# A change to a kernel

A Trainium2 kernel in raw Bass. Each change is traced through the code before it is run; then its result is given, and at the end why.

## The inputs

From the reference program:

~~~python
kernel_name = 'mk_cond_resid_d2_seqx_r2_80887e'
_drawn_inputs = setup_inputs
def setup_inputs(seed: int=0):
    np.random.seed(seed)
    _w = jnp.asarray
    def _rec_inputs():
        import jax
        import jax.numpy as jnp
        _rk = jax.random.key(seed)
        x = 0.5 + 0.2887 * jax.random.normal(jax.random.fold_in(_rk, 1), (2, 2048, 512), jnp.float32)
        _lenS = 2048 - jax.random.randint(jax.random.fold_in(_rk, 7), (2,), 0, max(1, 2048 // 4) + 1, jnp.int32)
        _lenS2 = 2048 - jax.random.randint(jax.random.fold_in(_rk, 8), (2,), 0, max(1, 2048 // 4) + 1, jnp.int32)
        condB_zX = jax.random.uniform(jax.random.fold_in(_rk, 11), (2,), jnp.float32, 0.0, 0.983423)
        condB_zY = jax.random.uniform(jax.random.fold_in(_rk, 12), (2,), jnp.float32, 0.0, 0.979075)
        condB_zR = jax.random.uniform(jax.random.fold_in(_rk, 13), (2,), jnp.float32, 0.0, 0.9968)
        itok_B_0_2 = jax.random.randint(jax.random.fold_in(_rk, 14), (2,), 0, 3, jnp.int32)
        return (x, condB_zX, condB_zY, condB_zR, itok_B_0_2)
    x, condB_zX, condB_zY, condB_zR, itok_B_0_2 = _rec_inputs()
    def _L0_cond_setup():
        import jax, jax.numpy as jnp
        import numpy as np
        key = jax.random.key(seed)
        k1, k2, k3, k4 = jax.random.split(key, 4)
        B, H, W = (64, 512, 512)
        return {'y': jax.random.uniform(k1, (B, H, W), dtype=jnp.float32), 'zX': jax.random.uniform(k2, (B, 1), dtype=jnp.float32), 'zY': jax.random.uniform(k3, (B, 1), dtype=jnp.float32), 'zR': jax.random.uniform(k4, (B, 1), dtype=jnp.float32), 'dx': 1, 'dy': 1}
    _L0_cond_all = _L0_cond_setup()
    _L0_cond_in = {k: v for k, v in _L0_cond_all.items() if k in ()}
    del _L0_cond_all
    def _L1_cond_setup():
        import jax, jax.numpy as jnp
        import numpy as np
        NEG_INF = -1e+30
        key = jax.random.key(seed)
        k1, k2, k3, k4, k5 = jax.random.split(key, 5)
        B, S, D, A = (16, 512, 512, 128)
        hidden = jax.random.normal(k1, (B, S, D), dtype=jnp.float32)
        W1 = jax.random.normal(k2, (D, A), dtype=jnp.float32) / np.sqrt(D)
        b1 = jax.random.normal(k3, (A,), dtype=jnp.float32) * 0.01
        v = jax.random.normal(k4, (A,), dtype=jnp.float32) / np.sqrt(A)
        prompt_type_ids = jax.random.randint(k5, (B,), 0, 3, dtype=jnp.int32)
        return {'hidden': hidden, 'W1': W1, 'b1': b1, 'v': v, 'prompt_type_ids': prompt_type_ids}
    _L1_cond_all = _L1_cond_setup()
    _L1_cond_in = {k: v for k, v in _L1_cond_all.items() if k in ('W1', 'b1', 'v')}
    del _L1_cond_all
    return {'x': x, 'condB_zX': condB_zX, 'condB_zY': condB_zY, 'condB_zR': condB_zR, 'itok_B_0_2': itok_B_0_2, 'L1_cond_W1': _L1_cond_in['W1'], 'L1_cond_b1': _L1_cond_in['b1'], 'L1_cond_v': _L1_cond_in['v']}
def setup_inputs(seed=0):
    import zlib
    import numpy as np
    out = dict(_drawn_inputs(seed))
    spreads = {}
    factors = {}
    for name, (base, spread) in spreads.items():
        noise = np.random.default_rng([zlib.crc32(name.encode()), seed]).standard_normal(out[name].shape)
        drawn = base * np.exp(spread * noise) if base else spread * noise
        out[name] = jnp.asarray(drawn.astype(out[name].dtype))
    for name, factor in factors.items():
        out[name] = (out[name] * factor).astype(out[name].dtype)
    return out
~~~

## The kernel

This version passes the check below. Parts that the changes do not touch are left out, as marked.

~~~python
from contextlib import ExitStack
import concourse.bass as bass
from concourse import mybir
NB = 2
S = 2048
D = 512
A = 128
P = 128
DC = D // P
R = P - 2
KG = 8
GB = 4
FULL = 2 * KG
REST = S - FULL * R
HALF = P // 2
PAIRS = NB * KG + 1
LAST = NB * FULL
TILES = LAST + 1
BIG = 1.0e30
V_MAX = 20.0
# ... lines 21 to 29 stand in the diff
    ctx = ExitStack()
    with ctx:
        def sb(name, shape, dt=f32):
            return ctx.enter_context(nc.sbuf_tensor(name, shape, dt))
        def pb(name, shape):
            return ctx.enter_context(nc.psum_tensor(name, shape, f32))
        def sem(name):
            return ctx.enter_context(nc.semaphore(name))
        X1 = sb("X1", [P, TILES, D])
        xin = sb("xin", [P, XS, 2, D])
        xs = sb("xs", [P, 2, 2, D])
        lr = sb("lr", [P, 3, 2, D])
        sq = sb("sq", [P, 3, 2, D])
        x1T = sb("x1T", [P, 2, DC, GB * P])
        outs = sb("outs", [P, OS, D])
        hT = sb("hT", [A, GB * P])
        hTz = sb("hTz", [A, P])
        M4 = sb("M4", [P, 2, GB, P])
        Mz = sb("Mz", [P, P])
        ident = sb("ident", [P, P])
        offd = sb("offd", [P, P])
        tri = sb("tri", [P, 3, P])
        maskT = sb("maskT", [P, 2, P])
        triC = sb("triC", [P, 2, P])
        onesC = sb("onesC", [P, 3, P])
# ... lines 55 to 62 stand in the diff
        nzR = sb("nzR", [P, 3])
        one = sb("one", [P, 1])
        spare = sb("spare", [P, 1])
        cnti = sb("cnti", [P, FULL + 2], i32)
        cnt = sb("cnt", [P, FULL + 2])
# ... lines 68 to 74 stand in the diff
        pen = sb("pen", [P, 3, NB])
# ... lines 76 to 82 stand in the diff
        w1 = x1T[:, 0, :, :].rearrange("p c t -> p (c t)")
        w2 = x1T[:, 1, :, :].rearrange("p c t -> p (c t)")
        wgt = lr[:, 0:2, :, :].rearrange("p a b d -> p (a b d)")
        den = sq[:, 0:2, :, :].rearrange("p a b d -> p (a b d)")
# ... lines 87 to 89 left out
        mF = sb("mF", [P, R + FULL * R])
        mB = sb("mB", [P, S + 1])
# ... lines 92 to 106 stand in the diff
        s_msk = sem("s_msk")
        s_pool = sem("s_pool")
        s_tri = sem("s_tri")
        s_vabs = sem("s_vabs")
        s_v1 = sem("s_v1")
        s_bia = sem("s_bia")
        s_fast = sem("s_fast")
        s_xs = sem("s_xs")
# ... lines 115 to 120 stand in the diff
        s_nz = sem("s_nz")
        s_T = sem("s_T")
        s_xT = sem("s_xT")
        s_h = sem("s_h")
        s_hT = sem("s_hT")
        s_hz = sem("s_hz")
        s_hzT = sem("s_hzT")
# ... lines 128 to 130 left out
        s_cs = sem("s_cs")
        s_L = sem("s_L")
        s_lc = sem("s_lc")
# ... lines 134 to 139 stand in the diff
        s_dve = sem("s_dve")
        s_dg = [sem(f"s_dg{n}") for n in range(NB)]
        s_arg = [sem(f"s_arg{n}") for n in range(NB)]
        s_exp = [sem(f"s_exp{n}") for n in range(NB)]
        s_nat = [sem(f"s_nat{n}") for n in range(NB)]
        s_gst = [sem(f"s_gst{n}") for n in range(NB)]
        block = ctx.enter_context(nc.Block())
        def tiles_of(p):
            return (2 * p,) if p == PAIRS - 1 else (2 * p, 2 * p + 1)
        def kind(p):
            return 2 if p == PAIRS - 1 else p % 2
        def group(k):
            return tuple(range(GB * k, GB * k + GB))
        def in_order(j):
            return LAST if j == LAST else GB * (j // GB) + ORDER[j % GB]
# ... lines 155 to 162 stand in the diff
            return 3 if p < NB and h == 0 else 1
        def loaded(p, h):
            return 16 * sum(loads_of(q, h) for q in range(p % XS, p + 1, XS))
# ... lines 166 to 168 left out
        def _(sp):
            def load(p):
                to = xin[:, p % XS, :, :]
                if p >= XS:
# ... lines 173 to 178 stand in the diff
                        sp.dma_start(to[at:at + REST + 1, 0, :], x[n, S - REST - 1:S, :]).then_inc(s_x[p % XS][0], 16)
                        sp.dma_start(to[at + REST + 1:at + REST + 2, 0, :], x[n, S - 2:S - 1, :]).then_inc(s_x[p % XS][0], 16)
                    return
                for h, i in enumerate(tiles_of(p)):
                    n, r = place(i)
                    if r == 0:
                        sp.dma_start(to[2:P, h, :], x[n, 1:P - 1, :]).then_inc(s_x[p % XS][h], 16)
                        sp.dma_start(to[0:1, h, :], x[n, 1:2, :]).then_inc(s_x[p % XS][h], 16)
                        sp.dma_start(to[1:2, h, :], x[n, 0:1, :]).then_inc(s_x[p % XS][h], 16)
                    else:
                        sp.dma_start(to[:, h, :], x[n, r - 1:r - 1 + P, :]).then_inc(s_x[p % XS][h], 16)
            def store(j):
                i = in_order(j)
                src = outs[:, j % OS, :]
                sp.wait_ge(s_o, j + 1)
                if i == LAST:
                    for n in range(NB):
                        at = HALF * n + 1
                        sp.dma_start(out[n, S - REST:S, :], src[at:at + REST, :]).then_inc(s_store[j % OS], 16)
# ... lines 198 to 213 stand in the diff
        def x_there(eng, p, h):
# ... lines 215 to 251 stand in the diff
                act.wait_ge(s_T, i + 1)
# ... lines 253 to 269 stand in the diff
                if k == 0:
                    act.wait_ge(s_bia, 2)
                nc.scalar.activation(e[:, i:i + GB], sps[:, i:i + GB], ACT.Exp,
                                     bias=bia[:, 0:1], scale=scl[:, 0:1]).then_inc(s_e, 1)
            def exp_last():
                act.wait_ge(s_s, KG)
                nc.scalar.activation(e[:, LAST:TILES], sps[:, LAST:TILES], ACT.Exp,
                                     bias=bia[:, 1:2], scale=scl[:, 1:2]).then_inc(s_e, 1)
            def weights(k):
                act.wait_ge(s_e, k + 1)
                if k >= 2:
                    act.wait_ge(s_U, GB * (k - 1))
                if k == 0:
                    act.wait_ge(s_msk, 1)
                for m in range(GB):
                    i = in_order(GB * k + m)
                    nc.scalar.activation(M4[:, k % 2, i - GB * k, :], maskT[:, 0, :], ACT.Copy, scale=e[:, i:i + 1]).then_inc(s_M, 1)
# ... lines 287 to 310 stand in the diff
                        keep_x1T(i)
# ... lines 312 to 326 stand in the diff
                        act.wait_ge(s_arg[n], 2)
                        nc.scalar.activation(w, w, ACT.Exp).then_inc(s_exp[n], 1)
                    for q in range(OS):
                        act.wait_ge(s_store[q], stored(q))
# ... lines 331 to 344 stand in the diff
            def link(ins):
                seq[0] += 1
                ins.then_inc(s_pool, 1)
                pool.wait_ge(s_pool, seq[0])
            def left_right(p):
# ... lines 350 to 356 stand in the diff
            def add_square(p):
# ... lines 358 to 402 stand in the diff
            def chain(s):
                seq = [0]
                def link(ins):
                    seq[0] += 1
                    ins.then_inc(s, 1)
                    dve.wait_ge(s, seq[0])
# ... lines 409 to 465 stand in the diff
                link(vec.tensor_scalar(t[:, 2, :], t[:, 2, :], -1.0, 1.0, ALU.mult, ALU.add))
                for k, flag in enumerate((1, 0, 2)):
                    link(vec.tensor_scalar(allow[:, k, :], t[:, flag, :], -1.0, 1.0, ALU.mult, ALU.add))
                link(vec.tensor_scalar(pen[:, :, :], allow[:, :, :], BIG, -BIG, ALU.mult, ALU.add))
                link(vec.tensor_tensor(cslope[:, :], t[:, 0, :], t[:, 1, :], ALU.subtract))
                link(vec.tensor_scalar(cbase[:, :], t[:, 1, :], float(S + 1), None, ALU.mult))
# ... lines 472 to 497 stand in the diff
                vec.tensor_tensor(sps[:, LN + i:LN + i + GB].rearrange("p (n h) -> p n h", n=NB),
                                  sps[:, LC + i:LC + i + GB].rearrange("p (n h) -> p n h", n=NB), count, ALU.mult).then_inc(s_lc, 1)
                dve.wait_ge(s_lc, k + 1)
                vec.reciprocal(fac[:, i:i + GB], sps[:, LN + i:LN + i + GB]).then_inc(s_f, 1)
            def factors_last():
                dve.wait_ge(s_Lz, 1)
                vec.tensor_tensor(sps[:, LN + LAST:LN + TILES], sps[:, LC + LAST:LC + TILES], cnt[:, FULL:FULL + 1], ALU.mult).then_inc(s_lc, 1)
                dve.wait_ge(s_lc, KG + 1)
                vec.reciprocal(fac[:, LAST:TILES], sps[:, LN + LAST:LN + TILES]).then_inc(s_f, 1)
            def output(j):
                i = in_order(j)
                dve.wait_ge(s_U, j + 1)
# ... lines 510 to 550 stand in the diff
                def turned(to, full, rest):
                    for h in range(2):
                        lk(vec.transpose(tb[:, :, :], full(h)))
                        for q in range(4):
                            a, b = (1 if q == 0 else 0), (31 if q == 3 else 32)
                            for c in range(4):
                                at = R * h + 32 * q + a - 1
                                cols = to[32 * c:32 * c + 32, 0:FULL * R].rearrange("p (k r) -> p k r", r=2 * R)
# ... lines 559 to 611 left out
                for c in range(DC):
# ... lines 613 to 637 left out
                    for q in range(4):
                        for b in range(2):
                            at = HALF * n + 32 * b
                            lk(vec.tensor_copy(natm[at:at + 32, 32 * q:32 * q + 32], tbm[32 * q:32 * q + 32, 32 * b:32 * b + 32]))
                    half = slice(HALF * n, HALF * (n + 1))
# ... lines 643 to 660 stand in the diff
                    x_there(pe, p, h)
                    last = mm(xps[:, h, :], tri[:, n, :], xin[:, p % XS, h, :], start=True, stop=True)
                last.then_inc(s_A, 1)
            def turn(i):
                pe.wait_ge(s_ev, i // 2 + 1)
# ... lines 666 to 679 stand in the diff
            def w1_last():
                pe.wait_ge(s_xT, TILES)
                pe.wait_ge(s_ev, PAIRS)
                for c in range(DC):
                    last = mm(xps[:, 0, 0:P], W1s[:, c, :], x1T[:, KG % 2, c, 0:P], start=(c == 0), stop=(c == DC - 1))
                last.then_inc(s_hz, 1)
            def scores(k):
# ... lines 687 to 697 stand in the diff
                to = sps[:, LC + i:LC + i + GB]
                pe.wait_ge(s_e, KG + 1 if k == KG - 1 else k + 1)
                pe.wait_ge(s_msk, 1)
                pe.wait_ge(s_cs, 2 * k + 2)
                mm(to, triC[:, 0, :], e[:, i:i + GB], start=True, stop=False)
                mm(to, onesC[:, 0, :], cs[:, :, 2 * k:2 * k + 2], start=False, stop=True).then_inc(s_L, 1)
            def lengths_last():
                to = sps[:, LC + LAST:LC + TILES]
                pe.wait_ge(s_cs, 2 * KG + 1)
                mm(to, triC[:, 1, :], e[:, LAST:TILES], start=True, stop=False)
                mm(to, onesC[:, 1, :], cs[:, 0, FULL:FULL + 1], start=False, stop=False)
                mm(to, onesC[:, 2, :], cs[:, 1, FULL:FULL + 1], start=False, stop=True).then_inc(s_Lz, 1)
# ... lines 710 to 746 stand in the diff
                if k >= 1:
                    pooled(j)
                    pooled(j + 1)
                scores(k)
# ... lines 751 to 766 stand in the diff
_INS = ["x", "condB_zX", "condB_zY", "condB_zR", "itok_B_0_2", "L1_cond_W1", "L1_cond_b1", "L1_cond_v"]
# ... lines 768 to 781 left out
~~~

## The check

Each version is built for the chip and then run in the instruction-level simulator with its race detector on. The run must end, and the outputs must be finite and agree with the reference within bounds. A version can fail by a data race, a semaphore race, a deadlock, NaN or inf, wrong values, a read of memory that it has not written, or a refusal by the build. The simulator fills memory that was never written with NaN and refuses most reads of bytes that still belong to an earlier tile.

## Change 1, to the kernel above

~~~diff
--- before.py
+++ after.py
@@ -21,9 +21,8 @@
 CLAMP = 80.0
 XS = 4
 OS = 6
-WARM = 17
+WARM = 6
 ORDER = (0, 2, 1, 3)
-FILL = 8
 def build(nc, x, zX, zY, zR, itok, W1, b1, v, out):
     f32, i32 = mybir.dt.float32, mybir.dt.int32
     ALU, ACT = mybir.AluOpType, mybir.ActivationFunctionType
@@ -55,8 +54,8 @@
         scl = sb("scl", [P, 2])
         bia = sb("bia", [P, 2])
         W1s = sb("W1s", [P, DC, A])
-        b1s = sb("b1s", [A, 1])
-        vs = sb("vs", [A, 1])
+        vb = sb("vb", [A, 2])
+        zrow = sb("zrow", [1, 3, NB])
         vabs = sb("vabs", [A, 1])
         z = sb("z", [P, 3, 3])
         cdia = sb("cdia", [P, 3])
@@ -68,7 +67,8 @@
         e = sb("e", [P, TILES])
         cs = sb("cs", [P, NB, FULL + 1])
         fac = sb("fac", [P, TILES])
-        ti = sb("ti", [P, NB], i32)
+        ti = sb("ti", [1, NB], i32)
+        tfrow = sb("tfrow", [1, NB])
         tf = sb("tf", [P, NB])
         t = sb("t", [P, 3, NB])
         allow = sb("allow", [P, 3, NB])
@@ -76,7 +76,7 @@
         cslope = sb("cslope", [P, NB])
         cbase = sb("cbase", [P, NB])
         fast = sb("fast", [P, NB])
-        fasti = sb("fasti", [P, NB], i32)
+        fasti = sb("fasti", [P, 1], i32)
         srow = xin[:, 0:2, :, :].rearrange("p a b d -> p (a b d)")
         w0 = xin[:, 2:4, :, :].rearrange("p a b d -> p (a b d)")
         XT = xs[:, :, :, :].rearrange("p a b d -> p (a b d)")
@@ -92,15 +92,26 @@
         nat = outs[:, 0:4, :].rearrange("p (h a) (k d) -> p h (a k) d", h=2, d=P)
         natm = outs[:, 4, 0:P]
         xps = pb("xps", [P, 2, D])
-        tps = [pb(f"tps{k}", [P, D]) for k in range(2)]
-        U = [pb(f"U{k}", [P, D]) for k in range(2)]
+        tps = pb("tps", [P, 2, D])
+        U = pb("U", [P, 2, D])
         hps = pb("hps", [P, D])
         sps = pb("sps", [P, D])
         LC, LN = 64, 128
+        unit = hTz[0:1, :]
+        rows = M4[0:1, 1, 0:2, :]
+        zall, col, total, tall = sps[:, 256:262], sps[:, 262:264], sps[:, 264:265], sps[:, 266:268]
         s_x = [[sem(f"s_x_slot{k}_{h}") for h in range(2)] for k in range(XS)]
         s_small = sem("s_small")
         s_ti = sem("s_ti")
         s_w = sem("s_w")
+        s_rows = sem("s_rows")
+        s_zall = sem("s_zall")
+        s_col = sem("s_col")
+        s_vb = sem("s_vb")
+        s_tf = sem("s_tf")
+        s_set = sem("s_set")
+        s_z = sem("s_z")
+        s_cnt = sem("s_cnt")
         s_one = sem("s_one")
         s_con = sem("s_con")
         s_pat = sem("s_pat")
@@ -115,6 +126,7 @@
         s_sq = sem("s_sq")
         s_lr = sem("s_lr")
         s_A = sem("s_A")
+        s_st0 = sem("s_st0")
         s_ev = sem("s_ev")
         s_loc = sem("s_loc")
         s_xq = sem("s_xq")
@@ -134,6 +146,7 @@
         s_Lz = sem("s_Lz")
         s_f = sem("s_f")
         s_c = sem("s_c")
+        s_cz = sem("s_cz")
         s_U = sem("s_U")
         s_o = sem("s_o")
         s_store = [sem(f"s_store{k}") for k in range(OS)]
@@ -155,8 +168,16 @@
         def place(i):
             k, b = divmod(i, GB)
             return b // 2, R * (2 * k + b % 2)
-        def small(eng, k, zz):
-            eng.dma_start(z[:, k, 0:NB], zz.rearrange("(a n) -> a n", a=1).to_broadcast([P, NB])).then_inc(s_small, 16)
+        def bank(j):
+            if j < LAST - 2:
+                return U[:, j % 2, :]
+            return tps[:, 0, :] if j == LAST else xps[:, j % 2, :]
+        def carried(j):
+            i = in_order(j)
+            n, r = place(i)
+            if r == R * (FULL - 1):
+                return HALF * n, LAST
+            return 0, i + 1 if i % 2 == 0 else i + GB - 1
         def loads_of(p, h):
             if p == PAIRS - 1:
                 return 4 if h == 0 else 0
@@ -173,6 +194,8 @@
                     sp.wait_ge(s_sq, p - XS + 1)
                     sp.wait_ge(s_xs, p - XS + 1)
                     sp.wait_ge(s_A, p - XS + 1)
+                    if p == XS:
+                        sp.wait_ge(s_st0, 1)
                 if p == PAIRS - 1:
                     for n in range(NB):
                         at = HALF * n
@@ -198,16 +221,24 @@
                 else:
                     n, r = place(i)
                     sp.dma_start(out[n, r:r + R, :], src[1:R + 1, :]).then_inc(s_store[j % OS], 16)
-            for p in range(2 * XS):
+            load(0)
+            load(1)
+            sp.dma_start(W1s[:, :, :], W1.rearrange("(c p) a -> p c a", p=P)).then_inc(s_w, 16)
+            sp.dma_start(rows[:, 0, :], v.rearrange("(o a) -> o a", o=1)).then_inc(s_rows, 16)
+            sp.dma_start(rows[:, 1, :], b1.rearrange("(o a) -> o a", o=1)).then_inc(s_rows, 16)
+            sp.dma_start(ti[:, :], itok.rearrange("(o n) -> o n", o=1)).then_inc(s_ti, 16)
+            for p in range(2, 2 * XS - 1):
                 load(p)
-            for k in range(KG + 1):
+            for k in range(KG):
                 j = GB * (k - 1)
                 for h in range(2):
-                    if 2 * k + 2 * XS + h < PAIRS:
-                        load(2 * k + 2 * XS + h)
+                    if 2 * k + 2 * XS - 1 + h < PAIRS:
+                        load(2 * k + 2 * XS - 1 + h)
                     if k >= 1:
                         store(j + 2 * h)
                         store(j + 2 * h + 1)
+            for j in range(GB * (KG - 1), LAST):
+                store(j)
             store(LAST)
             for q in range(OS):
                 sp.wait_ge(s_store[q], stored(q))
@@ -215,37 +246,33 @@
             eng.wait_ge(s_x[p % XS][h], loaded(p, h))
         @block.scalar
         def _(act):
-            small(act, 0, zX)
-            small(act, 1, zY)
-            small(act, 2, zR)
-            act.dma_start(W1s[:, :, :], W1.rearrange("(c p) a -> p c a", p=P)).then_inc(s_w, 16)
-            act.dma_start(b1s[:, :], b1.rearrange("(p a) -> p a", a=1)).then_inc(s_w, 16)
-            act.dma_start(vs[:, :], v.rearrange("(p a) -> p a", a=1)).then_inc(s_w, 16)
-            act.dma_start(ti[:, :], itok.rearrange("(a n) -> a n", a=1).to_broadcast([P, NB])).then_inc(s_ti, 16)
+            for q, zz in enumerate((zX, zY, zR)):
+                act.dma_start(zrow[:, q, :], zz.rearrange("(o n) -> o n", o=1)).then_inc(s_small, 16)
             act.wait_ge(s_one, 1)
             nc.scalar.activation(spare[:, :], one[:, :], ACT.Exp)
             def x_scaled(p):
-                w = len(tiles_of(p))
+                w, n = len(tiles_of(p)), kind(p)
                 for h in range(w):
                     x_there(act, p, h)
-                if p >= 2:
-                    act.wait_ge(s_lr, p - 1)
-                if p == PAIRS - 1:
-                    act.wait_ge(s_tri, 3)
-                else:
-                    act.wait_ge(s_small, 48)
-                nc.scalar.activation(xs[:, p % 2, 0:w, :], xin[:, p % XS, 0:w, :], ACT.Copy,
-                                     scale=z[:, 0, kind(p):kind(p) + 1]).then_inc(s_xs, 1)
+                if p >= 3:
+                    act.wait_ge(s_lr, p - 2)
+                act.wait_ge(s_z, 1)
+                to = tps[:, :, :] if p == 0 else xs[:, p % 2, 0:w, :]
+                nc.scalar.activation(to, xin[:, p % XS, 0:w, :], ACT.Copy, scale=z[:, 0, n:n + 1]).then_inc(s_xs, 1)
             def x_squared(p):
                 w = len(tiles_of(p))
-                if p >= 3:
-                    act.wait_ge(s_loc, p - 2)
-                nc.scalar.activation(sq[:, p % 3, 0:w, :], xin[:, p % XS, 0:w, :], ACT.Square).then_inc(s_xq, 1)
-                act.wait_ge(s_xq, p + 1)
-                if p == 0:
-                    act.wait_ge(s_nz, 1)
-                nc.scalar.activation(sq[:, p % 3, 0:w, :], sq[:, p % 3, 0:w, :], ACT.Copy,
-                                     scale=nzR[:, kind(p):kind(p) + 1]).then_inc(s_sq, 1)
+                if p == 3:
+                    act.wait_ge(s_st0, 1)
+                if p >= 4:
+                    act.wait_ge(s_loc, p - 3)
+                to = sq[:, p % 3, 0:w, :]
+                nc.scalar.activation(to, xin[:, p % XS, 0:w, :], ACT.Square).then_inc(s_sq if p == 0 else s_xq, 1)
+            def square_scaled(p):
+                w, n = len(tiles_of(p)), kind(p)
+                act.wait_ge(s_xq, p)
+                act.wait_ge(s_z, 1)
+                to = sq[:, p % 3, 0:w, :]
+                nc.scalar.activation(to, to, ACT.Copy, scale=nzR[:, n:n + 1]).then_inc(s_sq, 1)
             def keep_x1T(i):
                 k = i // GB
                 b = i - GB * k
@@ -253,17 +280,17 @@
                 if k >= 2:
                     act.wait_ge(s_h, k - 1)
                 nc.scalar.activation(x1T[:, k % 2, :, b * P:(b + 1) * P],
-                                     tps[i % 2][:, :].rearrange("p (c t) -> p c t", c=DC), ACT.Copy).then_inc(s_xT, 1)
+                                     tps[:, i % 2, :].rearrange("p (c t) -> p c t", c=DC), ACT.Copy).then_inc(s_xT, 1)
             def tanh(k):
                 act.wait_ge(s_h, k + 1)
                 if k >= 1:
                     act.wait_ge(s_s, k)
                 if k == 0:
-                    act.wait_ge(s_w, 48)
-                nc.scalar.activation(hT[:, :], hps[:, :], ACT.Tanh, bias=b1s[:, 0:1]).then_inc(s_hT, 1)
+                    act.wait_ge(s_vb, 1)
+                nc.scalar.activation(hT[:, :], hps[:, :], ACT.Tanh, bias=vb[:, 1:2]).then_inc(s_hT, 1)
             def tanh_last():
                 act.wait_ge(s_hz, 1)
-                nc.scalar.activation(hTz[:, :], xps[:, 0, 0:P], ACT.Tanh, bias=b1s[:, 0:1]).then_inc(s_hzT, 1)
+                nc.scalar.activation(hTz[:, :], xps[:, 0, 0:P], ACT.Tanh, bias=vb[:, 1:2]).then_inc(s_hzT, 1)
             def exp(k):
                 i = GB * k
                 act.wait_ge(s_s, k + 1)
@@ -287,24 +314,43 @@
             def weights_last():
                 act.wait_ge(s_e, KG + 1)
                 nc.scalar.activation(Mz[:, :], maskT[:, 1, :], ACT.Copy, scale=e[:, LAST:TILES]).then_inc(s_M, 1)
+            def carry(j):
+                at, to = carried(j)
+                act.wait_ge(s_U, j + 1)
+                nc.scalar.activation(X1[at:at + 1, to, :], bank(j)[0:1, :], ACT.Copy).then_inc(s_cz, 1)
             def pair(p):
                 if p < PAIRS:
                     x_scaled(p)
                     x_squared(p)
-            for p in range(3):
-                pair(p)
+                    square_scaled(p)
+            x_scaled(0)
+            x_scaled(1)
+            x_squared(0)
+            x_squared(1)
+            square_scaled(1)
+            x_scaled(2)
+            x_squared(2)
             for i in (0, 1):
                 keep_x1T(i)
-            pair(3)
+            square_scaled(2)
             for i in (2, 3):
                 keep_x1T(i)
-            pair(4)
+            pair(3)
             for k in range(KG):
-                pair(2 * k + 5)
+                pair(2 * k + 4)
+                if k == KG - 1:
+                    keep_x1T(LAST)
                 tanh(k)
                 if k + 1 < KG:
+                    if 2 * k + 5 < PAIRS:
+                        x_scaled(2 * k + 5)
                     for i in group(k + 1)[0:2]:
                         keep_x1T(i)
+                    if 2 * k + 5 < PAIRS:
+                        x_squared(2 * k + 5)
+                        square_scaled(2 * k + 5)
+                else:
+                    tanh_last()
                 exp(k)
                 if k + 1 < KG:
                     for i in group(k + 1)[2:4]:
@@ -312,15 +358,13 @@
                 else:
                     exp_last()
                 weights(k)
-                if k + 2 == KG:
-                    keep_x1T(LAST)
-                    tanh_last()
-                pair(2 * k + 6)
             weights_last()
+            for j in range(GB * (KG - 1), LAST):
+                carry(j)
             act.wait_ge(s_fast, 1)
-            short = [act.value_load(fasti[0:1, n:n + 1]) for n in range(NB)]
-            for n in range(NB):
-                with act.If(short[n] == 0):
+            short = act.value_load(fasti[0:1, 0:1])
+            with act.If(short == 0):
+                for n in range(NB):
                     act.wait_ge(s_arg[n], 1)
                     nc.scalar.activation(ab[:, :, :], ab[:, :, :], ACT.Exp).then_inc(s_exp[n], 1)
                     for q, w in enumerate((w0, w1, w2)):
@@ -331,14 +375,14 @@
                     for c in range(DC):
                         act.wait_ge(s_nat[n], c + 1)
                         cols = slice(c * P, (c + 1) * P)
-                        rows = out[n, 0:FULL * R, :].rearrange("(k h q) d -> q h k d", h=2, q=R)
+                        where = out[n, 0:FULL * R, :].rearrange("(k h q) d -> q h k d", h=2, q=R)
                         for h in range(2):
-                            act.dma_start(rows[:, h, :, cols], nat[1:R + 1, h, :, :]).then_inc(s_gst[n], 16)
+                            act.dma_start(where[:, h, :, cols], nat[1:R + 1, h, :, :]).then_inc(s_gst[n], 16)
                         at = HALF * n + 1
                         act.dma_start(out[n, S - REST:S, cols], natm[at:at + REST, :]).then_inc(s_gst[n], 16)
                     act.wait_ge(s_gst[n], 48 * DC)
-                with act.Else():
-                    act.nop()
+            with act.Else():
+                act.nop()
         @block.gpsimd
         def _(pool):
             seq = [0]
@@ -350,7 +394,7 @@
                 w = len(tiles_of(p))
                 src, to = xs[:, p % 2, 0:w, :], lr[:, p % 3, 0:w, :]
                 pool.wait_ge(s_xs, p + 1)
-                if p >= 3:
+                if p >= 4:
                     pool.wait_ge(s_ev, p - 2)
                 pool.tensor_tensor(to[:, :, 0:D:D - 1], src[:, :, 1:D - 1:D - 3], src[:, :, 1:D - 1:D - 3], ALU.add)
                 pool.tensor_tensor(to[:, :, 1:D - 1], src[:, :, 0:D - 2], src[:, :, 2:D], ALU.add).then_inc(s_lr, 1)
@@ -358,45 +402,49 @@
                 w = len(tiles_of(p))
                 to = lr[:, p % 3, 0:w, :]
                 pool.wait_ge(s_sq, p + 1)
-                pool.wait_ge(s_lr, p + 1)
+                pool.wait_ge(s_lr, p)
                 pool.tensor_tensor(to, to, sq[:, p % 3, 0:w, :], ALU.add).then_inc(s_loc, 1)
             pool.memset(one[:, :], 1.0).then_inc(s_one, 1)
-            link(pool.memset(ident[:, :], 0.0))
+            pool.memset(unit, 1.0).then_inc(s_one, 1)
+            pool.wait_ge(s_set, 1)
             link(pool.affine_select(out=ident[:, :], in_=ident[:, :], compare_op=ALU.not_equal, fill=1.0, base=0,
                                     pattern=[[-1, P]], channel_multiplier=1))
-            link(pool.memset(offd[:, :], 0.0))
+            pool.wait_ge(s_set, 2)
             for side in (1, -1):
                 link(pool.affine_select(out=offd[:, :], in_=offd[:, :], compare_op=ALU.not_equal, fill=1.0, base=side,
                                         pattern=[[-1, P]], channel_multiplier=1))
             pool.nop().then_inc(s_con, 1)
-            link(pool.memset(scl[:, 0:1], 1.0))
+            pool.wait_ge(s_set, 4)
+            for q in range(2):
+                link(pool.affine_select(out=maskT[:, q, :], in_=maskT[:, q, :], compare_op=ALU.is_ge, fill=0.0, base=0,
+                                        pattern=[[1, P]], channel_multiplier=-1))
             link(pool.affine_select(out=scl[:, 0:1], in_=scl[:, 0:1], compare_op=ALU.is_ge, fill=0.0, base=R,
                                     pattern=[[0, 1]], channel_multiplier=-1))
             link(pool.memset(scl[0:1, 0:1], 0.0))
-            link(pool.memset(maskT[:, :, :], 1.0))
-            for q in range(2):
-                link(pool.affine_select(out=maskT[:, q, :], in_=maskT[:, q, :], compare_op=ALU.is_ge, fill=0.0, base=0,
-                                        pattern=[[1, P]], channel_multiplier=-1))
+            pool.nop().then_inc(s_pat, 1)
             link(pool.iota(cnti[:, 0:FULL], pattern=[[R, FULL]], base=0, channel_multiplier=1))
             link(pool.iota(cnti[:, FULL:FULL + 2], pattern=[[-HALF, 2]], base=FULL * R, channel_multiplier=1))
-            pool.nop().then_inc(s_pat, 1)
+            link(pool.tensor_copy(cnt[:, :], cnti[:, :]))
+            link(pool.tensor_copy(cnt[HALF:P, FULL:FULL + 1], cnt[HALF:P, FULL + 1:FULL + 2]))
+            link(pool.memset(cnt[0:1, :], 1.0))
+            pool.nop().then_inc(s_cnt, 1)
             def sums(k):
                 for h in range(2):
                     pool.wait_ge(s_e, k + 1)
                     pool.wait_ge(s_cs, 2 * k + h + 1)
                     q = 2 * k + h
                     pool.tensor_tensor(cs[:, :, q + 1], cs[:, :, q], e[:, GB * k + h:GB * k + h + 3:2], ALU.add).then_inc(s_cs, 1)
-            for p in range(5):
+            for p in range(1, 4):
                 left_right(p)
                 add_square(p)
             for k in range(KG):
+                if 2 * k + 4 < PAIRS:
+                    left_right(2 * k + 4)
+                    add_square(2 * k + 4)
                 if 2 * k + 5 < PAIRS:
                     left_right(2 * k + 5)
                     add_square(2 * k + 5)
                 sums(k)
-                if 2 * k + 6 < PAIRS:
-                    left_right(2 * k + 6)
-                    add_square(2 * k + 6)
         @block.vector
         def _(dve):
             vec = nc.vector
@@ -409,57 +457,80 @@
                 return link
             link = chain(s_dve)
             glink = [chain(s) for s in s_dg]
-            def masks():
-                dve.wait_ge(s_pat, 1)
+            def settings():
+                vec.memset(ident[:, :], 0.0).then_inc(s_set, 1)
+                vec.memset(offd[:, :], 0.0).then_inc(s_set, 1)
+                vec.memset(maskT[:, :, :], 1.0).then_inc(s_set, 1)
+                vec.memset(scl[:, 0:1], 1.0).then_inc(s_set, 1)
                 link(vec.memset(scl[:, 1:2], 0.0))
                 for n in range(NB):
                     link(vec.memset(scl[HALF * n:HALF * n + REST, 1:2], 1.0))
                     link(vec.memset(scl[HALF * n:HALF * n + 1, 1:2], 0.0))
                     link(vec.memset(scl[HALF * n + REST:HALF * n + REST + 1, 1:2], 1.0))
+                link(vec.memset(onesC[:, :, :], 0.0))
+                vec.memset(cs[:, :, 0:1], 0.0).then_inc(s_cs, 1)
+            def masks():
+                dve.wait_ge(s_pat, 1)
                 link(vec.memset(maskT[0:HALF, 1, HALF:P], 0.0))
                 link(vec.tensor_copy(triC[:, :, :], maskT[:, :, :]))
                 link(vec.memset(triC[0:1, :, 1:P], 0.0))
                 link(vec.memset(triC[HALF:HALF + 1, 1, HALF + 1:P], 0.0))
                 link(vec.tensor_copy(maskT[:, 0, 0:1], scl[:, 0:1]))
                 link(vec.memset(maskT[0:1, 0, 0:1], 1.0))
-                link(vec.memset(onesC[:, :, :], 0.0))
                 for q, (a, b) in enumerate(((1, P), (1, HALF), (HALF + 1, P))):
                     link(vec.tensor_copy(onesC[:, q, a:b], scl[:, 0:1].to_broadcast([P, b - a])))
-                link(vec.tensor_copy(cnt[:, :], cnti[:, :]))
-                link(vec.tensor_copy(cnt[HALF:P, FULL:FULL + 1], cnt[HALF:P, FULL + 1:FULL + 2]))
-                link(vec.memset(cnt[0:1, :], 1.0))
-                vec.memset(cs[:, :, 0:1], 0.0).then_inc(s_cs, 1)
                 vec.nop().then_inc(s_msk, 1)
             def constants():
-                dve.wait_ge(s_small, 48)
+                dve.wait_ge(s_zall, 1)
+                each = zall.rearrange("p (q n) -> p q n", n=NB)
                 for n in range(NB):
                     half = slice(HALF * n, HALF * (n + 1))
-                    link(vec.tensor_copy(z[half, :, 2:3], z[half, :, n:n + 1]))
+                    link(vec.tensor_copy(z[half, :, 2:3], each[half, :, n:n + 1]))
+                link(vec.tensor_copy(z[:, :, 0:2], each))
+                vec.tensor_scalar(nzR[:, :], z[:, 2, :], -1.0, None, ALU.mult).then_inc(s_z, 1)
                 link(vec.tensor_tensor(cdia[:, :], z[:, 0, :], z[:, 1, :], ALU.add))
                 link(vec.scalar_tensor_tensor(out=cdia[:, :], in0=cdia[:, :], scalar=-2.0, in1=z[:, 2, :], op0=ALU.mult, op1=ALU.add))
                 link(vec.tensor_scalar(cdia[:, :], cdia[:, :], 1.0, None, ALU.add))
-                vec.tensor_scalar(nzR[:, :], z[:, 2, :], -1.0, None, ALU.mult).then_inc(s_nz, 1)
                 dve.wait_ge(s_con, 1)
             def tridiagonal(n):
                 link(vec.tensor_scalar(tri[:, n, :], ident[:, :], cdia[:, n:n + 1], None, ALU.mult))
                 vec.scalar_tensor_tensor(out=tri[:, n, :], in0=offd[:, :], scalar=z[:, 1, n:n + 1], in1=tri[:, n, :],
                                          op0=ALU.mult, op1=ALU.add).then_inc(s_tri, 1)
+            def first_pair():
+                to = U[:, :, :]
+                dve.wait_ge(s_xs, 1)
+                edge, inner = slice(1, D - 1, D - 3), slice(1, D - 1)
+                vec.scalar_tensor_tensor(out=to[:, :, 0:D:D - 1], in0=xin[:, 0, :, edge], scalar=z[:, 0, 0:1],
+                                         in1=tps[:, :, edge], op0=ALU.mult, op1=ALU.add)
+                link(vec.scalar_tensor_tensor(out=to[:, :, inner], in0=xin[:, 0, :, 0:D - 2], scalar=z[:, 0, 0:1],
+                                              in1=tps[:, :, 2:D], op0=ALU.mult, op1=ALU.add))
+                dve.wait_ge(s_A, 1)
+                dve.wait_ge(s_sq, 1)
+                vec.scalar_tensor_tensor(out=X1[:, 0:2, :], in0=sq[:, 0, :, :], scalar=nzR[:, 0:1], in1=xps[:, :, :],
+                                         op0=ALU.mult, op1=ALU.add).then_inc(s_st0, 1)
+                dve.wait_ge(s_st0, 1)
+                vec.tensor_tensor(X1[:, 0:2, :], X1[:, 0:2, :], to, ALU.add).then_inc(s_ev, 1)
             def evict(p):
                 w = len(tiles_of(p))
                 dve.wait_ge(s_A, p + 1)
-                dve.wait_ge(s_loc, p + 1)
+                dve.wait_ge(s_loc, p)
                 vec.tensor_tensor(X1[:, 2 * p:2 * p + w, :], xps[:, 0:w, :], lr[:, p % 3, 0:w, :], ALU.add).then_inc(s_ev, 1)
-            def absolute():
-                dve.wait_ge(s_w, 48)
-                vec.scalar_tensor_tensor(out=vabs[:, :], in0=vs[:, :], scalar=-1.0, in1=vs[:, :], op0=ALU.mult, op1=ALU.max).then_inc(s_vabs, 1)
+            def columns():
+                dve.wait_ge(s_col, 1)
+                vec.tensor_copy(vb[:, :], col).then_inc(s_vb, 1)
+                dve.wait_ge(s_vb, 1)
+                vec.scalar_tensor_tensor(out=vabs[:, :], in0=vb[:, 0:1], scalar=-1.0, in1=vb[:, 0:1],
+                                         op0=ALU.mult, op1=ALU.max).then_inc(s_vabs, 1)
+            def tokens():
+                dve.wait_ge(s_ti, 16)
+                vec.tensor_copy(tfrow[:, :], ti[:, :]).then_inc(s_tf, 1)
             def biases():
                 dve.wait_ge(s_v1, 1)
                 dve.wait_ge(s_msk, 1)
                 for q in range(2):
-                    vec.tensor_scalar(bia[:, q:q + 1], scl[:, q:q + 1], U[0][:, 0:1], -1.0, ALU.mult, ALU.mult).then_inc(s_bia, 1)
+                    vec.tensor_scalar(bia[:, q:q + 1], scl[:, q:q + 1], total, -1.0, ALU.mult, ALU.mult).then_inc(s_bia, 1)
             def flags():
-                dve.wait_ge(s_ti, 16)
-                link(vec.tensor_copy(tf[:, :], ti[:, :]))
+                link(vec.tensor_copy(tf[:, :], tall))
                 link(vec.tensor_scalar(t[:, 0, :], tf[:, :], 0.0, None, ALU.is_equal))
                 link(vec.tensor_scalar(t[:, 1, :], tf[:, :], 1.0, None, ALU.is_equal))
                 link(vec.tensor_tensor(t[:, 2, :], t[:, 0, :], t[:, 1, :], ALU.add))
@@ -472,26 +543,25 @@
                 link(vec.scalar_tensor_tensor(out=cbase[:, :], in0=t[:, 2, :], scalar=float(S - 1), in1=cbase[:, :],
                                               op0=ALU.mult, op1=ALU.add))
                 link(vec.tensor_scalar(fast[:, :], t[:, 0, :], 0.0, None, ALU.mult))
-                link(vec.tensor_scalar(fast[:, :], fast[:, :], U[0][:, 0:1], V_MAX, ALU.add, ALU.is_le))
+                link(vec.tensor_scalar(fast[:, :], fast[:, :], total, V_MAX, ALU.add, ALU.is_le))
                 link(vec.tensor_tensor(fast[:, :], fast[:, :], t[:, 0, :], ALU.mult))
-                vec.tensor_copy(fasti[:, :], fast[:, :]).then_inc(s_fast, 1)
+                link(vec.tensor_tensor(fast[:, 0:1], fast[:, 0:1], fast[:, 1:2], ALU.mult))
+                vec.tensor_copy(fasti[:, :], fast[:, 0:1]).then_inc(s_fast, 1)
             def first_carries():
                 for n in range(NB):
                     i = 2 * n
                     dve.wait_ge(s_T, i + 1)
                     vec.memset(X1[0:1, i, :], 0.0).then_inc(s_c, 1)
             def carry(j):
-                i = in_order(j)
-                n, r = place(i)
-                at, to = 0, i + 1 if i % 2 == 0 else i + GB - 1
-                if r == R * (FULL - 1):
-                    at, to = HALF * n, LAST
+                at, to = carried(j)
                 dve.wait_ge(s_U, j + 1)
                 dve.wait_ge(s_T, to + 1)
-                vec.tensor_copy(X1[at:at + 1, to, :], U[j % 2][0:1, :]).then_inc(s_c, 1)
+                vec.tensor_copy(X1[at:at + 1, to, :], bank(j)[0:1, :]).then_inc(s_c, 1)
             def factors(k):
                 i = GB * k
                 dve.wait_ge(s_L, k + 1)
+                if k == 0:
+                    dve.wait_ge(s_cnt, 1)
                 if k == KG - 1:
                     dve.wait_ge(s_Lz, 1)
                 count = cnt[:, 2 * k:2 * k + 2].rearrange("p (o h) -> p o h", o=1).to_broadcast([P, NB, 2])
@@ -510,41 +580,44 @@
                 dve.wait_ge(s_f, j // GB + 1)
                 if j >= OS:
                     dve.wait_ge(s_store[j % OS], 16 * (j // OS))
-                vec.scalar_tensor_tensor(out=outs[:, j % OS, :], in0=U[j % 2][:, :], scalar=fac[:, i:i + 1], in1=X1[:, i, :],
+                if LAST - GB <= j < LAST:
+                    dve.wait_ge(s_cz, j - (LAST - GB) + 1)
+                vec.scalar_tensor_tensor(out=outs[:, j % OS, :], in0=bank(j), scalar=fac[:, i:i + 1], in1=X1[:, i, :],
                                          op0=ALU.mult, op1=ALU.add).then_inc(s_o, 1)
-            masks()
+            def middle(j):
+                for m in (0, 1):
+                    carry(j + m)
+                    output(j + m)
+            def ending():
+                middle(GB * (KG - 2))
+                middle(GB * (KG - 2) + 2)
+                factors(KG - 1)
+                factors_last()
+                for j in range(GB * (KG - 1), TILES):
+                    output(j)
+            settings()
             constants()
             tridiagonal(0)
             tridiagonal(1)
-            evict(0)
-            absolute()
+            first_pair()
+            columns()
+            tokens()
+            masks()
+            biases()
             evict(1)
-            biases()
             evict(2)
+            first_carries()
             flags()
-            evict(3)
-            first_carries()
             tridiagonal(2)
-            for k in range(KG):
+            for k in range(KG - 1):
                 j = GB * (k - 1)
-                if 2 * k + 4 < PAIRS:
-                    evict(2 * k + 4)
+                evict(2 * k + 3)
                 if k >= 1:
-                    for m in (0, 1):
-                        carry(j + m)
-                        output(j + m)
-                if 2 * k + 5 < PAIRS:
-                    evict(2 * k + 5)
+                    middle(j)
+                evict(2 * k + 4)
                 if k >= 1:
-                    for m in (2, 3):
-                        carry(j + m)
-                        output(j + m)
+                    middle(j + 2)
                 factors(k)
-            factors_last()
-            for j in range(GB * (KG - 1), LAST):
-                carry(j)
-                output(j)
-            output(LAST)
             def general(n):
                 lk = glink[n]
                 a_f, b_f, a_b, b_b = (ab[:, q, :] for q in range(4))
@@ -643,18 +716,21 @@
                     lk(vec.tensor_tensor(natm[half, :], natm[half, :], X1[half, LAST, cols], ALU.add))
                     vec.nop().then_inc(s_nat[n], 1)
             dve.wait_ge(s_fast, 1)
-            short = [dve.value_load(fasti[0:1, n:n + 1]) for n in range(NB)]
-            for n in range(NB):
-                with dve.If(short[n] == 0):
+            short = dve.value_load(fasti[0:1, 0:1])
+            with dve.If(short == 0):
+                ending()
+                for n in range(NB):
                     general(n)
-                with dve.Else():
-                    dve.nop()
+            with dve.Else():
+                ending()
         @block.tensor
         def _(pe):
             mm = nc.tensor.matmul
             def stencil(p):
                 n = kind(p)
-                if p >= 1:
+                if p == 1:
+                    pe.wait_ge(s_st0, 1)
+                elif p >= 2:
                     pe.wait_ge(s_ev, p)
                 pe.wait_ge(s_tri, n + 1)
                 for h, i in enumerate(tiles_of(p)):
@@ -666,14 +742,14 @@
                 if i >= 2:
                     pe.wait_ge(s_xT, i - 1)
                 for c in range(DC):
-                    last = nc.tensor.transpose(tps[i % 2][:, c * P:(c + 1) * P], X1[:, i, c * P:(c + 1) * P], ident[:, :])
+                    last = nc.tensor.transpose(tps[:, i % 2, c * P:(c + 1) * P], X1[:, i, c * P:(c + 1) * P], ident[:, :])
                 last.then_inc(s_T, 1)
             def w1_product(k):
                 pe.wait_ge(s_xT, GB * k + GB)
                 if k >= 1:
                     pe.wait_ge(s_hT, k)
                 else:
-                    pe.wait_ge(s_w, 48)
+                    pe.wait_ge(s_w, 16)
                 for c in range(DC):
                     last = mm(hps[:, :], W1s[:, c, :], x1T[:, k % 2, c, :], start=(c == 0), stop=(c == DC - 1))
                 last.then_inc(s_h, 1)
@@ -687,11 +763,14 @@
                 pe.wait_ge(s_hT, k + 1)
                 if k >= 1:
                     pe.wait_ge(s_f, k)
+                else:
+                    pe.wait_ge(s_bia, 2)
+                    pe.wait_ge(s_fast, 1)
                 for b, i in enumerate(group(k)):
-                    last = mm(sps[:, i:i + 1], hT[:, b * P:(b + 1) * P], vs[:, 0:1], start=True, stop=True)
+                    last = mm(sps[:, i:i + 1], hT[:, b * P:(b + 1) * P], vb[:, 0:1], start=True, stop=True)
                 if k == KG - 1:
                     pe.wait_ge(s_hzT, 1)
-                    last = mm(sps[:, LAST:TILES], hTz[:, :], vs[:, 0:1], start=True, stop=True)
+                    last = mm(sps[:, LAST:TILES], hTz[:, :], vb[:, 0:1], start=True, stop=True)
                 last.then_inc(s_s, 1)
             def lengths(k):
                 i = GB * k
@@ -710,37 +789,48 @@
             def pooled(j):
                 i, k = in_order(j), j // GB
                 pe.wait_ge(s_M, j + 1)
-                pe.wait_ge(s_c, j + 2 if j == LAST else j + 1)
-                if j >= 2:
+                pe.wait_ge(s_c, min(j, LAST - GB + 1) + 1)
+                if j >= LAST - 2:
+                    pe.wait_ge(s_cz, 4 if j == LAST else j - (LAST - 2) + 1)
+                elif j >= 2:
                     pe.wait_ge(s_o, j - 1)
-                else:
-                    pe.wait_ge(s_bia, 2)
-                    pe.wait_ge(s_fast, 1)
                 weights = Mz[:, :] if j == LAST else M4[:, k % 2, i - GB * k, :]
-                mm(U[j % 2][:, :], weights, X1[:, i, :], start=True, stop=True).then_inc(s_U, 1)
+                mm(bank(j), weights, X1[:, i, :], start=True, stop=True).then_inc(s_U, 1)
             def warm(count):
                 for _ in range(count):
-                    mm(hps[:, 0:P], ident[:, :], ident[:, :], start=True, stop=True)
+                    mm(hps[:, 0:P], one[:, 0:1].to_broadcast([P, P]), ident[:, :], start=True, stop=True)
+            pe.wait_ge(s_one, 2)
             pe.wait_ge(s_con, 1)
             warm(WARM)
+            pe.wait_ge(s_small, 48)
+            mm(zall, unit, zrow[:, :, :], start=True, stop=True).then_inc(s_zall, 1)
+            warm(8)
             stencil(0)
-            warm(FILL)
+            pe.wait_ge(s_z, 1)
+            pe.wait_ge(s_rows, 32)
+            mm(col[:, 0:1], rows[:, 0, :], one[0:1, 0:1], start=True, stop=True)
+            mm(col[:, 1:2], rows[:, 1, :], one[0:1, 0:1], start=True, stop=True).then_inc(s_col, 1)
+            warm(4)
             stencil(1)
-            pe.wait_ge(s_vabs, 1)
-            pe.wait_ge(s_one, 1)
-            mm(U[0][:, 0:1], one[:, 0:1].to_broadcast([A, P]), vabs[:, :], start=True, stop=True).then_inc(s_v1, 1)
-            stencil(2)
             for i in (0, 1):
                 turn(i)
-            stencil(3)
-            warm(FILL)
+            pe.wait_ge(s_vabs, 1)
+            pe.wait_ge(s_tf, 1)
+            mm(total, one[:, 0:1].to_broadcast([A, P]), vabs[:, :], start=True, stop=True)
+            mm(tall, unit, tfrow[:, :], start=True, stop=True).then_inc(s_v1, 1)
+            warm(4)
             for i in (2, 3):
                 turn(i)
+            stencil(2)
             for k in range(KG):
                 j = GB * (k - 1)
+                if k == KG - 1:
+                    turn(LAST)
                 w1_product(k)
-                if 2 * k + 4 < PAIRS:
-                    stencil(2 * k + 4)
+                if k == KG - 1:
+                    w1_last()
+                if 2 * k + 3 < PAIRS - 1:
+                    stencil(2 * k + 3)
                 if k + 1 < KG:
                     for i in group(k + 1)[0:2]:
                         turn(i)
@@ -751,16 +841,12 @@
                 if k + 1 < KG:
                     for i in group(k + 1)[2:4]:
                         turn(i)
-                if 2 * k + 5 < PAIRS:
-                    stencil(2 * k + 5)
-                if k + 2 == KG:
-                    turn(LAST)
+                if 2 * k + 4 < PAIRS:
+                    stencil(2 * k + 4)
                 if k >= 1:
                     pooled(j + 2)
                     pooled(j + 3)
                 lengths(k)
-                if k + 2 == KG:
-                    w1_last()
             lengths_last()
             for j in range(GB * (KG - 1), TILES):
                 pooled(j)
~~~

### Trace

1. Hunks in order.
   - Constants: `WARM` becomes 6, `FILL` goes.
   - Buffers: `vb`, `zrow`, `tfrow`, `ti` [1,2], `fasti` [P,1]. `tps` and `U` become [P,2,D]. Aliases are `unit` (hTz), `rows` (M4 slot 1) and `sps` columns 256 to 267.
   - Semaphores: `s_rows`, `s_zall`, `s_col`, `s_vb`, `s_tf`, `s_set`, `s_z`, `s_cnt`, `s_st0`, `s_cz`.
   - Helpers `bank` and `carried`.
   - SP: extra wait in `load(4)`, moved small loads, new load and store order.
   - Scalar: row loads, `x_scaled(0)` into `tps`, square split in two, late carries, a single If.
   - Pool: memsets moved away, `cnt` moved in, pairs from 1.
   - Vector: `settings`, `first_pair`, `columns`, `tokens`, `ending` in both branches.
   - Tensor: broadcasts by matmul, new order, last banks.

2. Space. PSUM is xps 2 + tps 2 + U 2 + hps 1 + sps 1 = 8 banks, as before. SBUF grows by tens of bytes; lines 87 to 89 are left out, so the total cannot be formed.

3. Are the row operands written before use? `unit` is set by Pool before `s_one` reaches 2, and PE has `pe.wait_ge(s_one, 2)`. `zrow` is covered by `s_small` 48, `rows` by `s_rows` 32, and `ti` by `s_ti` 16 then `s_tf`. Shapes: K=1, M=128, N=6, 1, 1 and 2, with fp32 output in PSUM. `rows` is first overwritten by `weights(1)`, after `s_e` 2, which follows PE's `scores`. `hTz` is overwritten by `tanh_last` after `s_hz`, which is later on PE.

4. Can PE write bank `sps` while Vector reads it? `zall` is read by linked copies, and `s_z` comes after them; PE waits `s_z` before `col`. The `col` read ends at `s_vb`, before `s_vabs`, on which PE waits before `total`. `total` and `tall` are read by `biases` and `flags`; `scores(0)` has waits for `s_bia` 2 and `s_fast` 1. The bank is never shared at one time.

5. Constants. Vector raises `s_set` 1 to 4; Pool waits 1 for `ident`, 2 for `offd`, 4 for `maskT` and `scl[:, 0:1]`. Vector's own linked writes then touch `scl[:, 1:2]`, other bytes. `masks` waits `s_pat`, and `factors(0)` waits `s_cnt`. Pool's `cnt` chain is linked at every op, which the Trainium skill's GPSIMD page asks for when cores read each other's partitions. `onesC` zeroing is linked before its copies.

6. `first_pair`. Scalar puts zX*x into both tps banks, then `s_xs` 1. Vector computes edges 0 and 511 from elements 1 and 510 as x*zX + tps, and inner as x[0:510]*zX + tps[2:512], matching the old sum. Does any op have two PSUM inputs? The first two have xin with tps, the third sq with xps, the last X1 with U: one each, as the PSUM page of the Trainium skill requires. sq slot 0 is unscaled here and `nzR` is applied in the op. `stencil(1)` reuses xps after `s_st0`. `turn(0)` reuses tps after `s_ev` 1. `load(4)` reuses xin slot 0 after `s_st0`.

7. Shifted counts, since `s_lr`, `s_loc` and `s_xq` now start at pair 1.
   - Pair 3: xs slot 1 was read by `left_right(1)`, wait `s_lr` 1. sq slot 0 is covered by `s_st0`. lr slot 0 has no earlier user.
   - Pair 4: xs waits `s_lr` 2, sq slot 1 waits `s_loc` 1, lr slot 1 waits `s_ev` 2, which is `evict(1)`.
   - Pair 16: `s_lr` 14, `s_loc` 13, `s_ev` 14. `evict(16)` waits `s_loc` 16, reached by pairs 1 to 16.
   - `s_sq` gets one increment per pair, pair 0 from `x_squared`.

8. Does the start deadlock? PE runs `zall`, `stencil(0)`, `col`, `stencil(1)`, turns 0 and 1, `total`, turns 2 and 3, `stencil(2)`. Turn 2 needs `s_ev` 2, so `evict(1)` after `masks` and `biases`; these need `s_pat` and `s_v1`, both earlier. `evict(1)` needs `square_scaled(1)`, which precedes the first `keep_x1T`. `evict(2)` needs `square_scaled(2)`, after keeps 0 and 1, whose turns are earlier. `flags` gives `s_fast` before `scores(0)`.

9. Middle trip k=3. Scalar does pair 10, `tanh(3)`, `x_scaled(11)`, keeps 16 and 17. `load(11)` is issued by SP at k=2 and waits for counts of 8, from `stencil(7)` at k=2. PE `stencil(9)` waits `s_ev` 9, from `evict(8)` at k=2. Vector `evict(9)` needs `s_loc` 9, from Pool at k=2. At k=6 SP has nothing left to load, since 15 and 16 went at k=4. Stores run 0 to 27, then 28 to 31, then LAST=32. No cycle appears.

10. k=7. `turn(LAST)` waits `s_ev` 17 and `s_xT` 31. `keep_x1T(LAST)` uses x1T slot 0 after `s_h` 7, while `w1_product(7)` uses slot 1. `w1_last` writes xps bank 0 after `s_ev` 17 and `s_xT` 33; `tanh_last` frees it, and `scores(7)` waits `s_hzT`.

11. Last pools. `s_c` ends at 2 + 28 = 30.

| j | bank | waits |
|---|---|---|
| 28 | U0 | `s_c` 29, `s_o` 27 |
| 29 | U1 | `s_c` 30, `s_o` 28 |
| 30 | xps0 | `s_c` 30, `s_cz` 1 |
| 31 | xps1 | `s_c` 30, `s_cz` 2 |
| 32 | tps0 | `s_c` 30, `s_cz` 4 |

Carries 28 and 29 go to tiles 29 and 31, pooled as j=30 and 31; carries 30 and 31 go to rows 0 and 64 of LAST. Each matches its wait. Scalar lacks `s_T` waits in `carry`, but its `keep_x1T` already waited for every turn up to 33.

12. Do Scalar and Vector read one bank together at the end? The PSUM page of the Trainium skill says read against read collides. `output(28)` waits `s_cz` 1, and up to `output(31)` waits `s_cz` 4, each after the Scalar carry on that bank. For LAST there is no carry.

13. The branch. `ending()` uses `s_c`, `s_o`, `s_lc`, `s_f`, not `link`, so emitting it in both arms leaves no stale sequence number, and one arm runs. `middle(24)` and `middle(26)` feed PE's pools 26 to 29 before `factors(7)` waits `s_L` 8, in PE's order. Scalar's carries lie before its own If. The new flag is the product of both fast flags; otherwise both rows take `general`, whose masks carry all three types through `allow` and `pen`. Part of `general` is left out, and its printed part is not altered. Its X1 reads follow `s_cz` 4.

14. Weighing. No fault was found. The riskiest new access is PE's reuse of xps for j=30 and 31, with Scalar and Vector both reading these banks; `dve.wait_ge(s_cz, j - (LAST - GB) + 1)` closes the readers, and `w1_last`'s `pe.wait_ge(s_ev, PAIRS)` with `s_hzT` closes the writer. What remains uncertain is the left-out part of `general` and of the allocations. The forecast is a pass.

Verdict before the run: it passes the check (chance of passing: 86 in 100).

### Result

The version passed the check. It also gave the right result on a Trainium2 chip.

## Why change 1 passed

A near version failed with a data race:

~~~text
RaceCondition: Single-core race (core 0)
WRITE(xin) without proper synchronization with prior op READ(xin) which is DVE instruction #25, but this WRITE is only synchronized with DVE instructions through #22. The current op is SDMA packets on HWDGE queue of SP (qSPDynamicHW) engines 0,1,2,3,4,5,6,7,8,9,10,11,12,13,14,15 (#16 on engine 0).
[cut]
~~~

From that version to this one:

~~~diff
--- before.py
+++ after.py
@@ -195,4 +195,6 @@
                     sp.wait_ge(s_xs, p - XS + 1)
                     sp.wait_ge(s_A, p - XS + 1)
+                    if p == XS:
+                        sp.wait_ge(s_st0, 1)
                 if p == PAIRS - 1:
                     for n in range(NB):
@@ -255,5 +257,5 @@
                 if p >= 3:
                     act.wait_ge(s_lr, p - 2)
-                act.wait_ge(s_z, 2 if n == 2 else 1)
+                act.wait_ge(s_z, 1)
                 to = tps[:, :, :] if p == 0 else xs[:, p % 2, 0:w, :]
                 nc.scalar.activation(to, xin[:, p % XS, 0:w, :], ACT.Copy, scale=z[:, 0, n:n + 1]).then_inc(s_xs, 1)
@@ -269,5 +271,5 @@
                 w, n = len(tiles_of(p)), kind(p)
                 act.wait_ge(s_xq, p)
-                act.wait_ge(s_z, 2 if n == 2 else 1)
+                act.wait_ge(s_z, 1)
                 to = sq[:, p % 3, 0:w, :]
                 nc.scalar.activation(to, to, ACT.Copy, scale=nzR[:, n:n + 1]).then_inc(s_sq, 1)
@@ -484,5 +486,5 @@
                 for n in range(NB):
                     half = slice(HALF * n, HALF * (n + 1))
-                    vec.tensor_copy(z[half, :, 2:3], each[half, :, n:n + 1])
+                    link(vec.tensor_copy(z[half, :, 2:3], each[half, :, n:n + 1]))
                 link(vec.tensor_copy(z[:, :, 0:2], each))
                 vec.tensor_scalar(nzR[:, :], z[:, 2, :], -1.0, None, ALU.mult).then_inc(s_z, 1)
~~~

`first_pair` makes Vector a direct reader of `xin` slot 0: the first two `scalar_tensor_tensor` calls take `xin[:, 0, :, ...]` as `in0`. `load(4)` refills that slot. Its general waits give only `s_sq` 1 and `s_xs` 1 from Scalar and `s_A` 1 from PE, and none follows these Vector reads. The line that orders them is `sp.wait_ge(s_st0, 1)` under `if p == XS`. `s_st0` rises on the third operation, after the linked inner read and behind the edge read on a strict FIFO queue.

The near version lacked that wait, and its message names a WRITE of `xin` by an SP DMA against a READ by DVE #25. Counting Vector's compute operations from 1 gives 13 in `settings`, 7 in `constants` (14 to 20), 21 and 22 for `tridiagonal(0)`, 23 and 24 for `tridiagonal(1)`, and 25 for the edge operation. `s_A` 1 needs `s_tri` 1, raised by #22, which matches "only synchronized with DVE instructions through #22". Which load is meant is likely `load(4)`.

The rule comes from the message: a DMA overwrite needs an order after every earlier reader. Later pairs have no Vector reader of `xin` in the printed loop; Scalar and PE read them, under the three general waits.

The trace in hindsight. The forecast was right. Step 6 decided it, with "`load(4)` reuses xin slot 0 after `s_st0`", the exact wait the near version lacked; step 14 ranked the `xps` reuse as riskier instead. The counts in steps 7, 9 and 11 recount correctly: `s_lr` 14, `s_loc` 13 and `s_ev` 14 for pair 16, and `s_c` ending at 30. The pass settles the start-up order of step 8 and the late carries of steps 11 and 12 for the simulator, and the chip run gave the right result. Step 13 rested partly on left-out lines of `general`, and step 2 on an SBUF total that could not be formed; the build settles the space. No run shown tells which arm of the If was taken.

To carry over. When a special first trip lets another engine read a rotating input slot directly, check that the DMA refilling that slot waits on a semaphore raised after that engine's last read, as well as on the usual readers.
